# A change to a kernel

A Trainium2 kernel in raw Bass. Each change is traced through the code before it is run; then its result is given, and at the end why.

## The inputs

From the reference program:

~~~python
kernel_name = 'mk_dlrm_tower_d1_rec_r8_e5a876'
~~~

The reference program's inputs, by name, type and shape:

~~~text
dense_ctx: float32 [512, 16]
ids: int32 [512, 40]
tbl_0: float32 [1000, 16]
tbl_1: float32 [12500, 16]
tbl_2: float32 [125000, 16]
tbl_3: float32 [125000, 16]
tbl_4: float32 [1250, 16]
tbl_5: float32 [125000, 16]
tbl_6: float32 [12500, 16]
tbl_7: float32 [1000, 16]
tbl_8: float32 [125000, 16]
tbl_9: float32 [12500, 16]
tbl_10: float32 [1000, 16]
tbl_11: float32 [12500, 16]
tbl_12: float32 [125000, 16]
tbl_13: float32 [12500, 16]
tbl_14: float32 [1000, 16]
tbl_15: float32 [1250, 16]
tbl_16: float32 [1250, 16]
tbl_17: float32 [1250, 16]
tbl_18: float32 [125000, 16]
tbl_19: float32 [1250, 16]
tbl_20: float32 [12500, 16]
tbl_21: float32 [1000, 16]
tbl_22: float32 [12500, 16]
tbl_23: float32 [12500, 16]
tbl_24: float32 [1250, 16]
tbl_25: float32 [125000, 16]
tbl_26: float32 [12500, 16]
tbl_27: float32 [125000, 16]
tbl_28: float32 [12500, 16]
tbl_29: float32 [125000, 16]
tbl_30: float32 [1000, 16]
tbl_31: float32 [1000, 16]
tbl_32: float32 [1250, 16]
tbl_33: float32 [1250, 16]
tbl_34: float32 [1000, 16]
tbl_35: float32 [125000, 16]
tbl_36: float32 [125000, 16]
tbl_37: float32 [1250, 16]
tbl_38: float32 [1250, 16]
tbl_39: float32 [125000, 16]
W_top1: float32 [400, 512]
b_top1: float32 [512]
W_top2: float32 [512, 256]
b_top2: float32 [256]
W_top3: float32 [256, 1]
L0_rec_k0: float32 [128, 40, 40]
L0_rec_k1: float32 [128, 128, 40]
L0_rec_k2: float32 [128, 128, 40]
~~~

## The kernel

This version passes the check below.

~~~python
from contextlib import ExitStack
import concourse.bass as bass
from concourse import mybir
B, M, D, H = 512, 40, 16, 128
P = 128
BT = B // P
KB = P // D
NK = P // KB
DG = 4
GROUPS = NK // DG
COLS = DG * P
GB = DG * KB
SH = 3
LOW = 64
ROWS = SH * M
NPAIR = (M // 2 + 1) // SH
MB = COLS // H
NB = M // MB
NQ = DG * NB
READERS = ("VSVSVSVSVS", "VSVSSVSVSS")
OWNER = "".join(READERS[j % 2] for j in range(DG))
RANK = [OWNER[:q].count(OWNER[q]) for q in range(NQ)]
V_AT = [OWNER[:NB * j].count("V") for j in range(DG + 1)]
S_AT = [OWNER[:NB * j].count("S") for j in range(DG + 1)]
ADD_AT = [S_AT[j] - j for j in range(DG + 1)]
NV, NS, NADD = V_AT[DG], S_AT[DG], ADD_AT[DG]
SECOND_Q = (1, 4, 8, 11, 15, 18, 22)
PROD_Q = tuple(q + 1 for q in SECOND_Q)
HIGH_Q = tuple(q + 3 for q in SECOND_Q)
LOW_Q = tuple(q + 4 for q in SECOND_Q)
PAIR_Q = tuple(q + 8 for q in SECOND_Q)
HR = 3
X0_BLOCKS_Q = (2, 33, 1, 18)
GRAM_Q = ((), (), (5, 9, 13, 17, 21, 25, 30, 35), (2, 6, 10, 14, 22, 29, 37))
FIRST_K = (0, 0, 0, len(GRAM_Q[2]))
LAST_GRAM_Q = 9
LAYER2_Q, LAYER2_STEPS = 12, 24
MLP1_Q, MLP2_Q, MLP3_Q = (3, 5, 7, 9), (15, 17), 23
X0_COLS_Q = (28, 29, 31, 32)
X0_OUT_Q = (29, 31, 33, 35)
SR = next(r for r in range(8, NADD + 1) if NADD % r == 0)
REDUCE_Q = 5
GATHER_AT = (0, 10, 22, 34, M)
GW = KB * M + KB
F1, F2 = 512, 256
ND = 16
O1, O2 = F1 // P, F2 // P
F32 = mybir.dt.float32
F32R = mybir.dt.float32r
I32 = mybir.dt.int32
ALU = mybir.AluOpType
ACT = mybir.ActivationFunctionType
AX = mybir.AxisListType
def build(nc, ids, tables, dense_t, k0a, k0b, k1, k2, w1, w1d, b1, w2, b2, w3, ident_in, mask_in, select_in, out):
    with ExitStack() as ctx:
        def sb(name, shape, dt=F32):
            return ctx.enter_context(nc.sbuf_tensor(name, shape, dt))
        def sem(name):
            return ctx.enter_context(nc.semaphore(name))
        pairs_hi = sb("pairs_hi", [ROWS, NPAIR * H], F32R)
        pairs_lo = sb("pairs_lo", [ROWS, NPAIR * H], F32R)
        select = sb("select", [LOW + M, (NPAIR + 1) * ROWS], F32R)
        k1_hi = sb("k1_hi", [H, M * H], F32R)
        k1_lo = sb("k1_lo", [H, M * H], F32R)
        k2_sb = sb("k2_sb", [H, M * H])
        w1_sb = sb("w1_sb", [P, 3, F1])
        w2_sb = sb("w2_sb", [P, O1, F2])
        w3_sb = sb("w3_sb", [P, O2])
        b1_sb = sb("b1_sb", [P, O1])
        b2_sb = sb("b2_sb", [P, O2])
        ident = sb("ident", [P, P])
        mask = sb("mask", [P, KB])
        idx = sb("idx", [P, M], I32)
        emb = sb("emb", [P, M * D])
        x0_g = sb("x0_g", [P, NK, M])
        x0_rep = sb("x0_rep", [ROWS, COLS])
        x0_and_dense = sb("x0_and_dense", [LOW + ND, P * D])
        x0_t = x0_and_dense[0:M, :]
        x0_split = sb("x0_split", [LOW + M, COLS], F32R)
        prod = sb("prod", [ROWS, 2, COLS])
        prod_hi = sb("prod_hi", [ROWS, HR, COLS], F32R)
        prod_lo = sb("prod_lo", [ROWS, HR, COLS], F32R)
        x1_sb = sb("x1_sb", [H, COLS])
        x1_hi = sb("x1_hi", [H, COLS], F32R)
        x1_lo = sb("x1_lo", [H, COLS], F32R)
        z0_sb = sb("z0_sb", [H, P])
        z0_mlp = sb("z0_mlp", [H, P])
        scaled = sb("scaled", [P, SR, COLS])
        sums = sb("sums", [P, DG, 2 * MB, H])
        x2_k = sb("x2_k", [P, NK, H])
        blocks = sb("blocks", [P, 2, DG, GW])
        gram = sb("gram", [H, NK, GW])
        z1_sb = sb("z1_sb", [H, P])
        z2_sb = sb("z2_sb", [H, P])
        h1_sb = sb("h1_sb", [P, O1, P])
        h2_sb = sb("h2_sb", [P, O2, P])
        y_sb = sb("y_sb", [1, P])
        w1d_sb = x0_and_dense[LOW:LOW + ND, 0:F1]
        dense_sb = x0_and_dense[LOW:LOW + ND, F1:F1 + P]
        pairs_b = prod[:].rearrange("p a c -> p (a c)")[:, 0:NPAIR * H]
        scaled_flat = scaled[:].rearrange("p a c -> p (a c)")
        select_stage = scaled_flat[0:LOW + M, 0:(NPAIR + 1) * ROWS]
        pairs = scaled_flat[0:ROWS, (NPAIR + 1) * ROWS:(NPAIR + 1) * ROWS + NPAIR * H]
        k1_stage = gram[:].rearrange("h k w -> h (k w)")[:, 0:M * H]
        ps = [ctx.enter_context(nc.psum_tensor(n, [P, COLS], F32))
              for n in ("ps_yv0", "ps_yv1", "ps_ys0", "ps_ys1", "ps_s0", "ps_s1", "ps_x1", "ps_tail")]
        ps_yv, ps_ys, ps_s, ps_x1, ps_tail = ps[0:2], ps[2:4], ps[4:6], ps[6], ps[7]
        idx_in = sem("idx_in")
        small_in = sem("small_in")
        k1_in = sem("k1_in")
        late_in = sem("late_in")
        gathered = sem("gathered")
        pairs_ready = sem("pairs_ready")
        halves_ready = sem("halves_ready")
        split_zeroed = sem("split_zeroed")
        k1h_ready = sem("k1h_ready")
        k1l_ready = sem("k1l_ready")
        blocks_zeroed = sem("blocks_zeroed")
        blocks_init = sem("blocks_init")
        x0_full = sem("x0_full")
        x0t_ready = sem("x0t_ready")
        x0h_ready = sem("x0h_ready")
        x0l_ready = sem("x0l_ready")
        rep_full = sem("rep_full")
        rep_ready = sem("rep_ready")
        shift_full = sem("shift_full")
        prod_ready = sem("prod_ready")
        prodh_ready = sem("prodh_ready")
        prodl_ready = sem("prodl_ready")
        pair_mm = sem("pair_mm")
        x1_ready = sem("x1_ready")
        x1h_ready = sem("x1h_ready")
        x1l_ready = sem("x1l_ready")
        yv_full = sem("yv_full")
        ys_full = sem("ys_full")
        mac_done = sem("mac_done")
        scaled_ready = sem("scaled_ready")
        pool_added = sem("pool_added")
        x2_ready = sem("x2_ready")
        x0g_full = sem("x0g_full")
        x0g_ready = sem("x0g_ready")
        blocks_in = (sem("even_blocks_in"), sem("odd_blocks_in"))
        gram_full = sem("gram_full")
        gram_ready = sem("gram_ready")
        z0_ready = sem("z0_ready")
        z0_copied = sem("z0_copied")
        z1_ready = sem("z1_ready")
        z2_full = sem("z2_full")
        z2_ready = sem("z2_ready")
        dense_in = sem("dense_in")
        h1_full = sem("h1_full")
        h1_ready = sem("h1_ready")
        h2_full = sem("h2_full")
        h2_ready = sem("h2_ready")
        y_full = sem("y_full")
        y_ready = sem("y_ready")
        y_stored = sem("y_stored")
        emb_v = emb[:].rearrange("p (m d) -> p m d", d=D)
        gram_v = gram[:, :, 0:KB * M].rearrange("h k (b m) -> h k b m", b=KB)
        x0t_v = x0_t.rearrange("m (k d b) -> m d k b", k=NK, d=D)
        out_v = out.rearrange("(t b) o -> t (o b)", t=BT)
        block = ctx.enter_context(nc.Block())
        @block.sync
        def _(sp):
            for dst, src in ((ident, ident_in), (mask, mask_in)):
                sp.dma_start(dst[:], src).then_inc(small_in, 16)
            for dst, src in ((pairs, k0a), (pairs_b, k0b), (select_stage, select_in)):
                sp.dma_start(dst, src).then_inc(small_in, 16)
            sp.dma_start(k1_stage, k1).then_inc(k1_in, 16)
            for dst, src in ((k2_sb, k2), (w1_sb, w1), (w2_sb, w2), (w3_sb, w3),
                             (b1_sb, b1), (b2_sb, b2)):
                sp.dma_start(dst[:], src).then_inc(late_in, 16)
            sp.dma_start(w1d_sb, w1d).then_inc(late_in, 16)
            def lay_blocks(g, dq):
                sp.wait_ge(x0g_ready, g + 1)
                sp.nop(nofuse=True)
                if isinstance(g, int) and g < 2:
                    sp.wait_ge(blocks_init, 1)
                else:
                    sp.wait_ge(gram_full, (g - 1) * DG)
                    sp.nop(nofuse=True)
                xv = x0_g[:, dq * DG:(dq + 1) * DG, :]
                for i in range(KB):
                    rows = slice(i, P, KB)
                    sp.dma_start(blocks[rows, dq % 2, :, i * M:(i + 1) * M], xv[rows]).then_inc(blocks_in[dq % 2], 16)
            def load_dense(t):
                sp.dma_start(dense_sb, dense_t[:, bass.ds(t * P, P)]).then_inc(dense_in, 16)
            def store_y(t):
                sp.wait_ge(y_ready, t + 1)
                sp.nop(nofuse=True)
                sp.dma_start(out_v[bass.ds(t, 1), :], y_sb[:]).then_inc(y_stored, 16)
                sp.wait_ge(y_stored, 16 * (t + 1))
                sp.nop(nofuse=True)
            def iteration(bt, tail):
                lay_blocks(bt * GROUPS, 0)
                lay_blocks(bt * GROUPS + 1, 1)
                if tail:
                    store_y(bt - 1)
                load_dense(bt)
                lay_blocks(bt * GROUPS + 2, 2)
                lay_blocks(bt * GROUPS + 3, 3)
            iteration(0, False)
            with sp.Fori(1, BT) as bt:
                iteration(bt, True)
            store_y(BT - 1)
        @block.tensor
        def _(pe):
            def x0_columns(t, c):
                if c == 0:
                    pe.wait_ge(gathered, (t + 1) * M * 16)
                    pe.nop(nofuse=True)
                    if not (isinstance(t, int) and t == 0):
                        pe.wait_ge(prod_ready, t * GROUPS * NPAIR)
                        pe.nop(nofuse=True)
                elif c >= 2:
                    pe.wait_ge(x0t_ready, t * GROUPS + c - 1)
                    pe.nop(nofuse=True)
                for i in range(D // GROUPS):
                    ins = pe.transpose(ps_s[c % 2][0:M, i * P:(i + 1) * P], emb_v[:, :, c * (D // GROUPS) + i],
                                       ident[:])
                ins.then_inc(x0_full, 1)
            def first_fields(L):
                if not (isinstance(L, int) and L == 0):
                    pe.wait_ge(prod_ready, L * NPAIR)
                pe.wait_ge(x0l_ready, L + 1)
                pe.matmul(ps_s[0][0:ROWS, :], select[:, 0:ROWS], x0_split[:],
                          start=True, stop=True).then_inc(rep_full, 1)
            def second_fields(L, t):
                if t == 1:
                    pe.wait_ge(rep_ready, L + 1)
                elif t > 1:
                    pe.wait_ge(prod_ready, L * NPAIR + t - 1)
                pe.matmul(ps_s[(t + 1) % 2][0:ROWS, :], select[:, (t + 1) * ROWS:(t + 2) * ROWS], x0_split[:],
                          start=True, stop=True).then_inc(shift_full, 1)
            def pair_matmul(L, t):
                if t == 0:
                    pe.wait_ge(x1_ready, L)
                pe.wait_ge(prodl_ready, L * NPAIR + t + 1)
                ks = slice(t * H, (t + 1) * H)
                pe.matmul(ps_x1[:], pairs_hi[:, ks], prod_hi[:, t % HR, :], start=(t == 0), stop=False)
                pe.matmul(ps_x1[:], pairs_lo[:, ks], prod_hi[:, t % HR, :], start=False, stop=False)
                pe.matmul(ps_x1[:], pairs_hi[:, ks], prod_lo[:, t % HR, :],
                          start=False, stop=(t == NPAIR - 1)).then_inc(pair_mm, 1)
            def bank(g, q):
                j, n, e = q // NB, q % NB, RANK[q]
                if n == 0:
                    pe.wait_ge(x1l_ready, g * DG + j + 1)
                if not (isinstance(g, int) and g == 0 and e < 2):
                    if OWNER[q] == "V":
                        pe.wait_ge(mac_done, (g * NV + e - 1) * MB)
                    else:
                        pe.wait_ge(scaled_ready, g * NS + e - 1)
                y, full = (ps_yv, yv_full) if OWNER[q] == "V" else (ps_ys, ys_full)
                hi, lo = x1_hi[:, j * P:(j + 1) * P], x1_lo[:, j * P:(j + 1) * P]
                ks = slice(n * COLS, (n + 1) * COLS)
                pe.matmul(y[e % 2][:], hi, k1_hi[:, ks], start=True, stop=False)
                pe.matmul(y[e % 2][:], hi, k1_lo[:, ks], start=False, stop=False)
                pe.matmul(y[e % 2][:], lo, k1_hi[:, ks], start=False, stop=True).then_inc(full, 1)
            def gram_block(t, k):
                n = t * NK + k
                pe.wait_ge(x2_ready, n + 1)
                if k % DG == 0:
                    pe.wait_ge(blocks_in[k // DG % 2], 16 * KB * (t * (GROUPS // 2) + k // DG // 2 + 1))
                if not (isinstance(n, int) and n == 0):
                    pe.wait_ge(gram_ready, n)
                pe.matmul(ps_tail[:, 0:GW], x2_k[:, k, :], blocks[:, k // DG % 2, k % DG, :],
                          start=True, stop=True).then_inc(gram_full, 1)
            def x0_blocks(g, t, dq):
                if dq == 0:
                    pe.wait_ge(x0t_ready, (t + 1) * GROUPS)
                    pe.nop(nofuse=True)
                for j in range(DG):
                    k = dq * DG + j
                    ins = pe.transpose(ps_tail[:, j * M:(j + 1) * M], x0_t[:, k * P:(k + 1) * P], ident[0:M, 0:M])
                ins.then_inc(x0g_full, 1)
            def layer2(t, m0, m1):
                if m0 == 0:
                    pe.wait_ge(gram_ready, (t + 1) * NK)
                for m in range(m0, m1):
                    ins = pe.matmul(ps_tail[:, 0:P].rearrange("o (k b) -> o k b", k=NK), k2_sb[:, m * H:(m + 1) * H],
                                    gram_v[:, :, :, m], start=(m == 0), stop=(m == M - 1))
                if m1 == M:
                    ins.then_inc(z2_full, 1)
            def mlp1(t, o):
                if o == 0:
                    pe.wait_ge(z2_ready, t + 1)
                    pe.wait_ge(z1_ready, t + 1)
                    pe.wait_ge(z0_copied, t + 1)
                    pe.wait_ge(dense_in, 16 * (t + 1))
                dst = ps_tail[:, o * P:(o + 1) * P]
                fs = slice(o * P, (o + 1) * P)
                pe.matmul(dst, w1_sb[:, 0, fs], z0_mlp[:], start=True, stop=False)
                pe.matmul(dst, w1_sb[:, 1, fs], z1_sb[:], start=False, stop=False)
                pe.matmul(dst, w1d_sb[:, fs], dense_sb, start=False, stop=False)
                ins = pe.matmul(dst, w1_sb[:, 2, fs], z2_sb[:], start=False, stop=True)
                if o == O1 - 1:
                    ins.then_inc(h1_full, 1)
            def mlp2(t, o):
                if o == 0:
                    pe.wait_ge(h1_ready, t + 1)
                for i in range(O1):
                    ins = pe.matmul(ps_tail[:, o * P:(o + 1) * P], w2_sb[:, i, o * P:(o + 1) * P],
                                    h1_sb[:, i, :], start=(i == 0), stop=(i == O1 - 1))
                if o == O2 - 1:
                    ins.then_inc(h2_full, 1)
            def mlp3(t):
                pe.wait_ge(h2_ready, t + 1)
                for i in range(O2):
                    ins = pe.matmul(ps_tail[0:1, 0:P], w3_sb[:, i:i + 1], h2_sb[:, i, :],
                                    start=(i == 0), stop=(i == O2 - 1))
                ins.then_inc(y_full, 1)
            def iteration(bt, tail, more):
                for dq in range(GROUPS):
                    g = bt * GROUPS + dq
                    L = g + 1
                    ahead = more or dq < GROUPS - 1
                    for q in range(NQ):
                        bank(g, q)
                        if ahead and q == 0:
                            first_fields(L)
                        if ahead and q in SECOND_Q:
                            second_fields(L, SECOND_Q.index(q))
                        if ahead and q in PAIR_Q:
                            pair_matmul(L, PAIR_Q.index(q))
                        if more and dq == GROUPS - 2 and q in X0_COLS_Q:
                            x0_columns(bt + 1, X0_COLS_Q.index(q))
                        if ahead and q == X0_BLOCKS_Q[dq]:
                            if dq == 0:
                                if tail:
                                    pe.wait_ge(gram_ready, bt * NK - 1)
                                else:
                                    pe.wait_ge(x0g_ready, 1)
                            elif dq == 1:
                                if tail:
                                    pe.wait_ge(y_ready, bt)
                                else:
                                    pe.wait_ge(x0g_ready, g + 1)
                            elif dq == 2:
                                pe.wait_ge(x0g_ready, g + 1)
                            else:
                                pe.wait_ge(gram_ready, bt * NK + GRAM_Q[dq].index(q) if q in GRAM_Q[dq] else
                                           bt * NK + FIRST_K[dq] + sum(p < q for p in GRAM_Q[dq]))
                            pe.nop(nofuse=True)
                            x0_blocks(L, bt + (dq + 1) // GROUPS, (dq + 1) % GROUPS)
                        if tail and dq == 0 and q == LAST_GRAM_Q:
                            pe.wait_ge(x0g_ready, g + 2)
                            gram_block(bt - 1, NK - 1)
                        if q in GRAM_Q[dq]:
                            if dq == 2 and q == GRAM_Q[dq][0] or ahead and dq == 3 and q == min(p for p in GRAM_Q[dq] if p > X0_BLOCKS_Q[dq]):
                                pe.wait_ge(x0g_ready, g + 2)
                            gram_block(bt, FIRST_K[dq] + GRAM_Q[dq].index(q))
                        if tail and dq == 0 and 0 <= q - LAYER2_Q < LAYER2_STEPS:
                            a = q - LAYER2_Q
                            layer2(bt - 1, a * M // LAYER2_STEPS, (a + 1) * M // LAYER2_STEPS)
                        if tail and dq == 1 and q in MLP1_Q:
                            mlp1(bt - 1, MLP1_Q.index(q))
                        if tail and dq == 1 and q in MLP2_Q:
                            mlp2(bt - 1, MLP2_Q.index(q))
                        if tail and dq == 1 and q == MLP3_Q:
                            mlp3(bt - 1)
            pe.wait_ge(small_in, 16 * 5)
            for c in range(GROUPS):
                x0_columns(0, c)
            x0_blocks(0, 0, 0)
            pe.wait_ge(halves_ready, 3)
            first_fields(0)
            second_fields(0, 0)
            second_fields(0, 1)
            for t in range(NPAIR):
                if t + 2 < NPAIR:
                    second_fields(0, t + 2)
                pair_matmul(0, t)
            pe.wait_ge(k1l_ready, 1)
            iteration(0, False, True)
            pe.wait_ge(late_in, 16 * 7)
            with pe.Fori(1, BT - 1) as bt:
                iteration(bt, True, True)
            iteration(BT - 1, True, False)
            t = BT - 1
            gram_block(t, NK - 1)
            layer2(t, 0, M)
            for o in range(O1):
                mlp1(t, o)
            for o in range(O2):
                mlp2(t, o)
            mlp3(t)
        @block.vector
        def _(dve):
            def macs(g, dq, q):
                j, n, e = q // NB, q % NB, RANK[q]
                dve.wait_ge(yv_full, g * NV + e + 1)
                for i in range(MB):
                    acc = sums[:, j, i, :]
                    y = ps_yv[e % 2][:, i * H:(i + 1) * H]
                    s = x0_g[:, dq * DG + j, n * MB + i:n * MB + i + 1]
                    if e == V_AT[j]:
                        ins = dve.tensor_scalar(acc, y, s, None, ALU.mult)
                    else:
                        dve.wait_ge(mac_done, (g * NV + e - 1) * MB + i + 1)
                        ins = dve.scalar_tensor_tensor(out=acc, in0=y, scalar=s, in1=acc, op0=ALU.mult, op1=ALU.add)
                    ins.then_inc(mac_done, 1)
            def reduce_x2(g, k):
                j = k % DG
                dve.wait_ge(mac_done, (g * NV + V_AT[j + 1]) * MB)
                dve.wait_ge(pool_added, g * NADD + ADD_AT[j + 1])
                if not (isinstance(g, int) and g < GROUPS):
                    dve.wait_ge(gram_full, (g - GROUPS) * DG + j + (2 if k == NK - 1 else 1))
                dve.tensor_reduce(x2_k[:, k, :], sums[:, j].rearrange("p s o -> p o s"),
                                  AX.X, ALU.add).then_inc(x2_ready, 1)
            def product(L, t):
                dve.wait_ge(shift_full, L * NPAIR + t + 1)
                if t == 0:
                    dve.wait_ge(rep_ready, L + 1)
                if t < 2:
                    dve.wait_ge(prodl_ready, L * NPAIR)
                else:
                    dve.wait_ge(prodl_ready, L * NPAIR + t - 1)
                dve.tensor_tensor(prod[:, t % 2, :], ps_s[(t + 1) % 2][0:ROWS, :], x0_rep[:],
                                  ALU.mult).then_inc(prod_ready, 1)
            def product_low(L, t):
                n = L * NPAIR + t
                dve.wait_ge(prodh_ready, n + 1)
                dve.tensor_tensor(prod_lo[:, t % HR, :], prod[:, t % 2, :], prod_hi[:, t % HR, :].bitcast(F32),
                                  ALU.subtract).then_inc(prodl_ready, 1)
            def x0_low(L, dq):
                dve.wait_ge(x0h_ready, L + 1)
                dve.tensor_tensor(x0_split[LOW:LOW + M, :], x0_t[:, dq * COLS:(dq + 1) * COLS],
                                  x0_split[0:M, :].bitcast(F32), ALU.subtract).then_inc(x0l_ready, 1)
            def x1_low(L, j0, j1):
                dve.wait_ge(x1h_ready, L * DG + j1)
                cs = slice(j0 * P, j1 * P)
                dve.tensor_tensor(x1_lo[:, cs], x1_sb[:, cs], x1_hi[:, cs].bitcast(F32),
                                  ALU.subtract).then_inc(x1l_ready, j1 - j0)
            def z0_sum(bt, g, dq):
                dve.wait_ge(x1_ready, g + 1)
                if dq == 0 and not (isinstance(bt, int) and bt == 0):
                    dve.wait_ge(z0_copied, bt)
                dve.tensor_reduce(z0_sb[:, dq * GB:(dq + 1) * GB].rearrange("h (k b) -> h k b", k=DG),
                                  x1_sb[:].rearrange("h (k d b) -> h k b d", k=DG, d=D),
                                  AX.X, ALU.add).then_inc(z0_ready, 1)
            def iteration(bt, more):
                for dq in range(GROUPS):
                    g = bt * GROUPS + dq
                    L = g + 1
                    ahead = more or dq < GROUPS - 1
                    dve.wait_ge(x0g_ready, g + 1)
                    for q in range(NQ):
                        if OWNER[q] == "V":
                            macs(g, dq, q)
                        if q == 2:
                            x1_low(g, DG - 1, DG)
                        if ahead and q in PROD_Q:
                            product(L, PROD_Q.index(q))
                        if ahead and q in LOW_Q:
                            product_low(L, LOW_Q.index(q))
                        if q % NB == REDUCE_Q and q > NB:
                            reduce_x2(g, dq * DG + q // NB - 1)
                        if q == REDUCE_Q and not (isinstance(g, int) and g == 0):
                            reduce_x2(g - 1, (dq * DG - 1) % NK)
                        if q == 30:
                            z0_sum(bt, g, dq)
                        if q == 36 and ahead:
                            x1_low(L, 0, DG - 1)
                        if q == (38 if dq == GROUPS - 2 else 34) and (more or dq < GROUPS - 2):
                            x0_low(L + 1, (dq + 2) % GROUPS)
            dve.memset(x0_split[:].bitcast(F32), 0.0).then_inc(split_zeroed, 1)
            dve.memset(blocks[:], 0.0).then_inc(blocks_zeroed, 1)
            dve.wait_ge(small_in, 16 * 5)
            dve.tensor_tensor(pairs, pairs, pairs_b, ALU.add).then_inc(pairs_ready, 1)
            dve.wait_ge(blocks_zeroed, 1)
            dve.tensor_copy(blocks[:].rearrange("p a j w -> p (a j) w")[:, :, KB * M:GW],
                            mask[:].unsqueeze(1).to_broadcast([P, 2 * DG, KB])).then_inc(blocks_init, 1)
            dve.wait_ge(k1h_ready, 1)
            dve.tensor_tensor(k1_lo[:], k1_stage, k1_hi[:].bitcast(F32), ALU.subtract).then_inc(k1l_ready, 1)
            dve.wait_ge(halves_ready, 2)
            dve.tensor_tensor(pairs_lo[:], pairs, pairs_hi[:].bitcast(F32), ALU.subtract).then_inc(halves_ready, 1)
            x0_low(0, 0)
            product(0, 0)
            for t in range(NPAIR):
                if t + 1 < NPAIR:
                    product(0, t + 1)
                product_low(0, t)
            x0_low(1, 1)
            x1_low(0, 0, DG - 1)
            iteration(0, True)
            with dve.Fori(1, BT - 1) as bt:
                iteration(bt, True)
            iteration(BT - 1, False)
            reduce_x2(BT * GROUPS - 1, NK - 1)
        @block.scalar
        def _(act):
            def scale_bank(g, dq, q):
                j, n, e = q // NB, q % NB, RANK[q]
                act.wait_ge(ys_full, g * NS + e + 1)
                first = e == S_AT[j]
                if first:
                    dst = sums[:, j, MB:2 * MB, :].rearrange("p s o -> p (s o)")
                    if not (isinstance(g, int) and g == 0):
                        act.wait_ge(x2_ready, (g - 1) * DG + j + 1)
                else:
                    add = ADD_AT[j] + e - S_AT[j] - 1
                    dst = scaled[:, add % SR, :]
                    if not (isinstance(g, int) and g == 0 and add < SR):
                        act.wait_ge(pool_added, g * NADD + add - SR + 1)
                for i in range(MB):
                    ins = act.activation(dst[:, i * H:(i + 1) * H], ps_ys[e % 2][:, i * H:(i + 1) * H], ACT.Copy,
                                         scale=x0_g[:, dq * DG + j, n * MB + i:n * MB + i + 1])
                ins.then_inc(scaled_ready, 1)
            def x0_out(t, c):
                act.wait_ge(x0_full, t * GROUPS + c + 1)
                if c == 0 and not (isinstance(t, int) and t == 0):
                    act.wait_ge(x0g_full, t * GROUPS)
                    act.wait_ge(x0l_ready, t * GROUPS)
                n = D // GROUPS
                act.activation(x0t_v[:, c * n:(c + 1) * n], ps_s[c % 2][0:M, :].rearrange("m (d k b) -> m d k b", d=n, k=NK),
                               ACT.Copy).then_inc(x0t_ready, 1)
            def x0_high(L, t, dq):
                act.wait_ge(x0t_ready, (t + 1) * GROUPS)
                if not (isinstance(L, int) and L == 0):
                    act.wait_ge(shift_full, L * NPAIR)
                act.activation(x0_split[0:M, :], x0_t[:, dq * COLS:(dq + 1) * COLS], ACT.Copy).then_inc(x0h_ready, 1)
            def x0g_out(g, t, dq):
                act.wait_ge(x0g_full, g + 1)
                if not (isinstance(g, int) and g < GROUPS):
                    act.wait_ge(mac_done, (g - GROUPS + 1) * NV * MB)
                    act.wait_ge(scaled_ready, (g - GROUPS + 1) * NS)
                    act.wait_ge(blocks_in[dq % 2], 16 * KB * ((t - 1) * (GROUPS // 2) + dq // 2 + 1))
                act.activation(x0_g[:, dq * DG:(dq + 1) * DG, :].rearrange("p k m -> p (k m)"), ps_tail[:, 0:DG * M],
                               ACT.Copy).then_inc(x0g_ready, 1)
            def replicas_out(L):
                act.wait_ge(rep_full, L + 1)
                act.wait_ge(prod_ready, L * NPAIR)
                act.activation(x0_rep[:], ps_s[0][0:ROWS, :], ACT.Copy).then_inc(rep_ready, 1)
            def product_high(L, t):
                n = L * NPAIR + t
                act.wait_ge(prod_ready, n + 1)
                if t < HR:
                    act.wait_ge(pair_mm, L * NPAIR)
                else:
                    act.wait_ge(pair_mm, n - HR + 1)
                act.activation(prod_hi[:, t % HR, :], prod[:, t % 2, :], ACT.Copy).then_inc(prodh_ready, 1)
            def x1_out(L):
                act.wait_ge(pair_mm, (L + 1) * NPAIR)
                act.wait_ge(z0_ready, L)
                act.wait_ge(x1l_ready, L * DG)
                act.activation(x1_sb[:], ps_x1[:], ACT.Copy).then_inc(x1_ready, 1)
            def x1_high(L, j0, j1):
                act.wait_ge(x1_ready, L + 1)
                if not (isinstance(L, int) and L == 0):
                    act.wait_ge(ys_full, (L - 1) * NS + S_AT[j1])
                cs = slice(j0 * P, j1 * P)
                act.activation(x1_hi[:, cs], x1_sb[:, cs], ACT.Copy).then_inc(x1h_ready, j1 - j0)
            def gram_out(t, k):
                act.wait_ge(gram_full, t * NK + k + 1)
                act.activation(gram[:, k, :], ps_tail[:, 0:GW], ACT.Copy).then_inc(gram_ready, 1)
            def z0_out(t):
                act.wait_ge(z0_ready, (t + 1) * GROUPS)
                if not (isinstance(t, int) and t == 0):
                    act.wait_ge(h1_full, t)
                act.activation(z0_mlp[:], z0_sb[:], ACT.Copy).then_inc(z0_copied, 1)
            def z1_out(t):
                act.wait_ge(gram_ready, (t + 1) * NK)
                act.activation(z1_sb[:].rearrange("h (k b) -> h k b", k=NK), gram[:, :, KB * M:GW],
                               ACT.Copy).then_inc(z1_ready, 1)
            def z2_out(t):
                act.wait_ge(z2_full, t + 1)
                act.activation(z2_sb[:], ps_tail[:, 0:P], ACT.Copy).then_inc(z2_ready, 1)
            def relu(t, full, ready, dst, bias, n):
                act.wait_ge(full, t + 1)
                for o in range(n):
                    ins = act.activation(dst[:, o, :], ps_tail[:, o * P:(o + 1) * P], ACT.Relu, bias=bias[:, o:o + 1])
                ins.then_inc(ready, 1)
            def y_out(t):
                act.wait_ge(y_full, t + 1)
                act.activation(y_sb[:], ps_tail[0:1, 0:P], ACT.Copy).then_inc(y_ready, 1)
            def iteration(bt, tail, more):
                for dq in range(GROUPS):
                    g = bt * GROUPS + dq
                    L = g + 1
                    ahead = more or dq < GROUPS - 1
                    act.wait_ge(x0g_ready, g + 1)
                    for q in range(NQ):
                        if OWNER[q] == "S":
                            scale_bank(g, dq, q)
                        if q == 1:
                            x1_high(g, DG - 1, DG)
                            if ahead:
                                replicas_out(L)
                        if ahead and q in HIGH_Q:
                            product_high(L, HIGH_Q.index(q))
                        if ahead and q == X0_BLOCKS_Q[dq] + 2:
                            x0g_out(L, bt + (dq + 1) // GROUPS, (dq + 1) % GROUPS)
                        if q - 2 in GRAM_Q[dq]:
                            gram_out(bt, FIRST_K[dq] + GRAM_Q[dq].index(q - 2))
                        if dq == GROUPS - 1 and q == 34:
                            z0_out(bt)
                        if tail and dq == 0 and q == LAST_GRAM_Q + 2:
                            gram_out(bt - 1, NK - 1)
                            z1_out(bt - 1)
                        if tail and dq == 0 and q == LAYER2_Q + LAYER2_STEPS + 1:
                            z2_out(bt - 1)
                        if tail and dq == 1 and q == MLP1_Q[-1] + 2:
                            relu(bt - 1, h1_full, h1_ready, h1_sb, b1_sb, O1)
                        if tail and dq == 1 and q == MLP2_Q[-1] + 2:
                            relu(bt - 1, h2_full, h2_ready, h2_sb, b2_sb, O2)
                        if tail and dq == 1 and q == MLP3_Q + 2:
                            y_out(bt - 1)
                        if more and dq == GROUPS - 2 and q in X0_OUT_Q:
                            x0_out(bt + 1, X0_OUT_Q.index(q))
                        if q == 33 and ahead:
                            x1_out(L)
                            x1_high(L, 0, DG - 1)
                        if q == (37 if dq == GROUPS - 2 else 31) and (more or dq < GROUPS - 2):
                            x0_high(L + 1, bt + (dq + 2) // GROUPS, (dq + 2) % GROUPS)
            act.wait_ge(small_in, 16 * 5)
            act.activation(select[:], select_stage, ACT.Copy).then_inc(halves_ready, 1)
            act.wait_ge(pairs_ready, 1)
            act.activation(pairs_hi[:], pairs, ACT.Copy).then_inc(halves_ready, 1)
            act.wait_ge(k1_in, 16)
            act.activation(k1_hi[:], k1_stage, ACT.Copy).then_inc(k1h_ready, 1)
            for c in range(GROUPS):
                x0_out(0, c)
            act.wait_ge(split_zeroed, 1)
            x0_high(0, 0, 0)
            x0g_out(0, 0, 0)
            replicas_out(0)
            for t in range(NPAIR):
                product_high(0, t)
            x0_high(1, 0, 1)
            x1_out(0)
            x1_high(0, 0, DG - 1)
            act.wait_ge(halves_ready, 3)
            act.wait_ge(late_in, 16 * 7)
            iteration(0, False, True)
            with act.Fori(1, BT - 1) as bt:
                iteration(bt, True, True)
            iteration(BT - 1, True, False)
            t = BT - 1
            gram_out(t, NK - 1)
            z1_out(t)
            z2_out(t)
            relu(t, h1_full, h1_ready, h1_sb, b1_sb, O1)
            relu(t, h2_full, h2_ready, h2_sb, b2_sb, O2)
            y_out(t)
        @block.gpsimd
        def _(pool):
            def gathers(t, f0, f1):
                for f in range(f0, f1):
                    pool.indirect_dma_start(emb[:, f * D:(f + 1) * D], None, tables[f],
                                            bass.IndirectOffsetOnAxis(ap=idx[:, f:f + 1], axis=0)).then_inc(gathered, 16)
            def load_idx(t):
                pool.wait_ge(gathered, t * M * 16)
                pool.nop(nofuse=True)
                pool.dma_start(idx[:], ids[bass.ds(t * P, P), :]).then_inc(idx_in, 16)
            def may_gather(t):
                pool.wait_ge(idx_in, 16 * (t + 1))
                pool.nop(nofuse=True)
                pool.wait_ge(x0_full, t * GROUPS)
                pool.nop(nofuse=True)
            def group(bt, dq, fetch):
                g = bt * GROUPS + dq
                far = dq == GROUPS - 1
                f0, f1 = GATHER_AT[(dq + 1) % GROUPS], GATHER_AT[(dq + 1) % GROUPS + 1]
                at = 3 if dq == GROUPS - 2 else 6
                if fetch and far:
                    load_idx(bt + 2)
                for j in range(DG):
                    dst = sums[:, j, MB:2 * MB, :].rearrange("p s o -> p (s o)")
                    for e in range(1, S_AT[j + 1] - S_AT[j]):
                        slot = ADD_AT[j] + e - 1
                        pool.wait_ge(scaled_ready, g * NS + S_AT[j] + e + 1)
                        if e > 1:
                            pool.wait_ge(pool_added, g * NADD + slot)
                        pool.tensor_tensor(dst, dst, scaled[:, slot % SR, :],
                                           ALU.add).then_inc(pool_added, 1)
                        if fetch and far and slot == 5:
                            may_gather(bt + 2)
                        f = f0 + slot - at
                        if fetch and f0 <= f < f1:
                            gathers(bt + 2 if far else bt + 1, f, f + 1)
            pool.dma_start(idx[:], ids[0:P, :]).then_inc(idx_in, 16)
            pool.wait_ge(idx_in, 16)
            gathers(0, 0, M)
            load_idx(1)
            may_gather(1)
            gathers(1, 0, GATHER_AT[1])
            for dq in range(GROUPS - 1):
                group(0, dq, True)
            with pool.Fori(0, BT - 2) as bt:
                group(bt, GROUPS - 1, True)
                for dq in range(GROUPS - 1):
                    group(bt + 1, dq, True)
            group(BT - 2, GROUPS - 1, False)
            for dq in range(GROUPS):
                group(BT - 1, dq, False)
def select_rows(np):
    i, j = np.tile(np.arange(M), SH), np.repeat(np.arange(SH), M)
    fields = np.concatenate([(i - NPAIR * j) % M] + [(i + t) % M for t in range(NPAIR)])
    out = np.zeros((LOW + M, fields.size), np.float32)
    for at in (0, LOW):
        out[at + fields, np.arange(fields.size)] = 1.0
    return out
def kernel(**inputs):
    import numpy as np
    from concourse import bacc
    from concourse.bass_utils import run_bass_kernel_spmd
    a = {k: np.asarray(v) for k, v in inputs.items()}
    k0 = a["L0_rec_k0"]
    i, j = np.tile(np.arange(M), SH), np.repeat(np.arange(SH), M)
    h = (i - NPAIR * j) % M
    lay_a, lay_b = [], []
    for t in range(NPAIR):
        shift, m = NPAIR * j + t, (i + t) % M
        lay_a.append(k0[:, h, m].T)
        twice = np.isin(shift, (0, M // 2))
        lay_b.append(np.where(twice[:, None], np.zeros((), k0.dtype), k0[:, m, h].T))
    arrays = {
        "ids": a["ids"],
        "dense_t": np.ascontiguousarray(a["dense_ctx"].T),
        "k0a": np.ascontiguousarray(np.concatenate(lay_a, axis=1)),
        "k0b": np.ascontiguousarray(np.concatenate(lay_b, axis=1)),
        "k1": np.ascontiguousarray(a["L0_rec_k1"].transpose(1, 2, 0)).reshape(H, M * H),
        "k2": np.ascontiguousarray(a["L0_rec_k2"].transpose(1, 2, 0)).reshape(H, M * H),
        "w1": np.ascontiguousarray(a["W_top1"][:3 * P].reshape(3, P, F1).transpose(1, 0, 2)),
        "w1d": np.ascontiguousarray(a["W_top1"][3 * P:]),
        "b1": np.ascontiguousarray(a["b_top1"].reshape(O1, P).T),
        "w2": np.ascontiguousarray(a["W_top2"].reshape(O1, P, F2).transpose(1, 0, 2)),
        "b2": np.ascontiguousarray(a["b_top2"].reshape(O2, P).T),
        "w3": np.ascontiguousarray(a["W_top3"].reshape(O2, P).T),
        "ident_in": np.eye(P, dtype=np.float32),
        "select_in": select_rows(np),
        "mask_in": np.tile(np.eye(KB, dtype=np.float32), (D, 1)),
    }
    tables = {f"tbl_{f}": a[f"tbl_{f}"] for f in range(M)}
    nc = bacc.Bacc("TRN2", target_bir_lowering=False, num_devices=1)
    def dram(name, array):
        return nc.dram_tensor(name, array.shape, mybir.dt.from_np(array.dtype), kind="ExternalInput").ap()
    args = {name: dram(name, array) for name, array in arrays.items()}
    tabs = [dram(name, array) for name, array in tables.items()]
    out = nc.dram_tensor("out", [B, 1], F32, kind="ExternalOutput").ap()
    build(nc, tables=tabs, out=out, **args)
    r = run_bass_kernel_spmd(nc, [{**arrays, **tables}], core_ids=[0])
    return r.results[0]["out"]
~~~

## The check

Each version is built for the chip and then run in the instruction-level simulator with its race detector on. The run must end, and the outputs must be finite and agree with the reference within bounds. A version can fail by a data race, a semaphore race, a deadlock, NaN or inf, wrong values, a read of memory that it has not written, or a refusal by the build. The simulator fills memory that was never written with NaN and refuses most reads of bytes that still belong to an earlier tile. The race detector takes semaphore waits and drains, with what follows from them, as order. Queue order serves between TensorE's matmuls and transposes, except in the row-tile case below; on another engine it does not order a compute instruction's write after an earlier compute instruction's read, whatever the distance. It also counts as data races, when nothing orders them, two engines on one PSUM bank and 32-partition quadrant, reads included; two matmuls from different row tiles of one tiling mode into one bank and quadrant; and two Pool instructions in which different Q7 cores both read or both write the same 16 partitions, the cores being counted from each operand's start partition. A wait on an engine's compute instruction covers its earlier compute instructions. Most reads of SBUF or PSUM bytes last written under another tensor's name are refused, padding included.

## Change 1, to the kernel above

~~~diff
--- before.py
+++ after.py
@@ -17,6 +17,7 @@
 MB = COLS // H
 NB = M // MB
 NQ = DG * NB
+YR = 5
 READERS = ("VSVSVSVSVS", "VSVSSVSVSS")
 OWNER = "".join(READERS[j % 2] for j in range(DG))
 RANK = [OWNER[:q].count(OWNER[q]) for q in range(NQ)]
@@ -24,7 +25,7 @@
 S_AT = [OWNER[:NB * j].count("S") for j in range(DG + 1)]
 ADD_AT = [S_AT[j] - j for j in range(DG + 1)]
 NV, NS, NADD = V_AT[DG], S_AT[DG], ADD_AT[DG]
-SECOND_Q = (1, 4, 8, 11, 15, 18, 22)
+SECOND_Q = (2, 5, 8, 11, 15, 18, 22)
 PROD_Q = tuple(q + 1 for q in SECOND_Q)
 HIGH_Q = tuple(q + 3 for q in SECOND_Q)
 LOW_Q = tuple(q + 4 for q in SECOND_Q)
@@ -36,8 +37,8 @@
 LAST_GRAM_Q = 9
 LAYER2_Q, LAYER2_STEPS = 12, 24
 MLP1_Q, MLP2_Q, MLP3_Q = (3, 5, 7, 9), (15, 17), 23
-X0_COLS_Q = (28, 29, 31, 32)
-X0_OUT_Q = (29, 31, 33, 35)
+X0_COLS_Q = (26, 28, 30, 32)
+X0_OUT_Q = (27, 29, 31, 33)
 SR = next(r for r in range(8, NADD + 1) if NADD % r == 0)
 REDUCE_Q = 5
 GATHER_AT = (0, 10, 22, 34, M)
@@ -103,8 +104,8 @@
         pairs = scaled_flat[0:ROWS, (NPAIR + 1) * ROWS:(NPAIR + 1) * ROWS + NPAIR * H]
         k1_stage = gram[:].rearrange("h k w -> h (k w)")[:, 0:M * H]
         ps = [ctx.enter_context(nc.psum_tensor(n, [P, COLS], F32))
-              for n in ("ps_yv0", "ps_yv1", "ps_ys0", "ps_ys1", "ps_s0", "ps_s1", "ps_x1", "ps_tail")]
-        ps_yv, ps_ys, ps_s, ps_x1, ps_tail = ps[0:2], ps[2:4], ps[4:6], ps[6], ps[7]
+              for n in ("ps_y0", "ps_y1", "ps_y2", "ps_y3", "ps_y4", "ps_s", "ps_x1", "ps_tail")]
+        ps_y, ps_s, ps_x1, ps_tail = ps[0:YR], ps[YR], ps[YR + 1], ps[YR + 2]
         idx_in = sem("idx_in")
         small_in = sem("small_in")
         k1_in = sem("k1_in")
@@ -159,6 +160,7 @@
         gram_v = gram[:, :, 0:KB * M].rearrange("h k (b m) -> h k b m", b=KB)
         x0t_v = x0_t.rearrange("m (k d b) -> m d k b", k=NK, d=D)
         out_v = out.rearrange("(t b) o -> t (o b)", t=BT)
+        ps_first = (ps_s, *ps_y[0:3])
         block = ctx.enter_context(nc.Block())
         @block.sync
         def _(sp):
@@ -205,32 +207,33 @@
             store_y(BT - 1)
         @block.tensor
         def _(pe):
-            def x0_columns(t, c):
+            def x0_columns(t, c, banks=(ps_s,)):
                 if c == 0:
                     pe.wait_ge(gathered, (t + 1) * M * 16)
                     pe.nop(nofuse=True)
                     if not (isinstance(t, int) and t == 0):
                         pe.wait_ge(prod_ready, t * GROUPS * NPAIR)
                         pe.nop(nofuse=True)
-                elif c >= 2:
-                    pe.wait_ge(x0t_ready, t * GROUPS + c - 1)
+                elif c >= len(banks):
+                    pe.wait_ge(x0t_ready, t * GROUPS + c - len(banks) + 1)
                     pe.nop(nofuse=True)
                 for i in range(D // GROUPS):
-                    ins = pe.transpose(ps_s[c % 2][0:M, i * P:(i + 1) * P], emb_v[:, :, c * (D // GROUPS) + i],
+                    ins = pe.transpose(banks[c % len(banks)][0:M, i * P:(i + 1) * P], emb_v[:, :, c * (D // GROUPS) + i],
                                        ident[:])
                 ins.then_inc(x0_full, 1)
             def first_fields(L):
                 if not (isinstance(L, int) and L == 0):
                     pe.wait_ge(prod_ready, L * NPAIR)
                 pe.wait_ge(x0l_ready, L + 1)
-                pe.matmul(ps_s[0][0:ROWS, :], select[:, 0:ROWS], x0_split[:],
+                pe.matmul(ps_s[0:ROWS, :], select[:, 0:ROWS], x0_split[:],
                           start=True, stop=True).then_inc(rep_full, 1)
-            def second_fields(L, t):
-                if t == 1:
+            def second_fields(L, t, banks=(ps_s,)):
+                n = len(banks)
+                if t == 0:
                     pe.wait_ge(rep_ready, L + 1)
-                elif t > 1:
-                    pe.wait_ge(prod_ready, L * NPAIR + t - 1)
-                pe.matmul(ps_s[(t + 1) % 2][0:ROWS, :], select[:, (t + 1) * ROWS:(t + 2) * ROWS], x0_split[:],
+                elif t >= n:
+                    pe.wait_ge(prod_ready, L * NPAIR + t - n + 1)
+                pe.matmul(banks[t % n][0:ROWS, :], select[:, (t + 1) * ROWS:(t + 2) * ROWS], x0_split[:],
                           start=True, stop=True).then_inc(shift_full, 1)
             def pair_matmul(L, t):
                 if t == 0:
@@ -245,17 +248,24 @@
                 j, n, e = q // NB, q % NB, RANK[q]
                 if n == 0:
                     pe.wait_ge(x1l_ready, g * DG + j + 1)
-                if not (isinstance(g, int) and g == 0 and e < 2):
-                    if OWNER[q] == "V":
-                        pe.wait_ge(mac_done, (g * NV + e - 1) * MB)
-                    else:
-                        pe.wait_ge(scaled_ready, g * NS + e - 1)
-                y, full = (ps_yv, yv_full) if OWNER[q] == "V" else (ps_ys, ys_full)
+                before = RANK[q - YR] + 1
+                if q >= YR and OWNER[q - YR] == "V":
+                    pe.wait_ge(mac_done, (g * NV + before) * MB)
+                elif q >= YR:
+                    pe.wait_ge(scaled_ready, g * NS + before)
+                elif isinstance(g, int) and g == 0:
+                    if q == 0:
+                        pe.wait_ge(prod_ready, NPAIR)
+                elif OWNER[q - YR] == "V":
+                    pe.wait_ge(mac_done, ((g - 1) * NV + before) * MB)
+                else:
+                    pe.wait_ge(scaled_ready, (g - 1) * NS + before)
+                y, full = ps_y[q % YR], yv_full if OWNER[q] == "V" else ys_full
                 hi, lo = x1_hi[:, j * P:(j + 1) * P], x1_lo[:, j * P:(j + 1) * P]
                 ks = slice(n * COLS, (n + 1) * COLS)
-                pe.matmul(y[e % 2][:], hi, k1_hi[:, ks], start=True, stop=False)
-                pe.matmul(y[e % 2][:], hi, k1_lo[:, ks], start=False, stop=False)
-                pe.matmul(y[e % 2][:], lo, k1_hi[:, ks], start=False, stop=True).then_inc(full, 1)
+                pe.matmul(y[:], hi, k1_hi[:, ks], start=True, stop=False)
+                pe.matmul(y[:], hi, k1_lo[:, ks], start=False, stop=False)
+                pe.matmul(y[:], lo, k1_hi[:, ks], start=False, stop=True).then_inc(full, 1)
             def gram_block(t, k):
                 n = t * NK + k
                 pe.wait_ge(x2_ready, n + 1)
@@ -360,15 +370,15 @@
                             mlp3(bt - 1)
             pe.wait_ge(small_in, 16 * 5)
             for c in range(GROUPS):
-                x0_columns(0, c)
+                x0_columns(0, c, ps_first)
             x0_blocks(0, 0, 0)
             pe.wait_ge(halves_ready, 3)
             first_fields(0)
-            second_fields(0, 0)
-            second_fields(0, 1)
+            for t in range(3):
+                second_fields(0, t, ps_first)
             for t in range(NPAIR):
-                if t + 2 < NPAIR:
-                    second_fields(0, t + 2)
+                if t + 3 < NPAIR:
+                    second_fields(0, t + 3, ps_first)
                 pair_matmul(0, t)
             pe.wait_ge(k1l_ready, 1)
             iteration(0, False, True)
@@ -391,7 +401,7 @@
                 dve.wait_ge(yv_full, g * NV + e + 1)
                 for i in range(MB):
                     acc = sums[:, j, i, :]
-                    y = ps_yv[e % 2][:, i * H:(i + 1) * H]
+                    y = ps_y[q % YR][:, i * H:(i + 1) * H]
                     s = x0_g[:, dq * DG + j, n * MB + i:n * MB + i + 1]
                     if e == V_AT[j]:
                         ins = dve.tensor_scalar(acc, y, s, None, ALU.mult)
@@ -407,7 +417,7 @@
                     dve.wait_ge(gram_full, (g - GROUPS) * DG + j + (2 if k == NK - 1 else 1))
                 dve.tensor_reduce(x2_k[:, k, :], sums[:, j].rearrange("p s o -> p o s"),
                                   AX.X, ALU.add).then_inc(x2_ready, 1)
-            def product(L, t):
+            def product(L, t, banks=(ps_s,)):
                 dve.wait_ge(shift_full, L * NPAIR + t + 1)
                 if t == 0:
                     dve.wait_ge(rep_ready, L + 1)
@@ -415,7 +425,7 @@
                     dve.wait_ge(prodl_ready, L * NPAIR)
                 else:
                     dve.wait_ge(prodl_ready, L * NPAIR + t - 1)
-                dve.tensor_tensor(prod[:, t % 2, :], ps_s[(t + 1) % 2][0:ROWS, :], x0_rep[:],
+                dve.tensor_tensor(prod[:, t % 2, :], banks[t % len(banks)][0:ROWS, :], x0_rep[:],
                                   ALU.mult).then_inc(prod_ready, 1)
             def product_low(L, t):
                 n = L * NPAIR + t
@@ -475,10 +485,10 @@
             dve.wait_ge(halves_ready, 2)
             dve.tensor_tensor(pairs_lo[:], pairs, pairs_hi[:].bitcast(F32), ALU.subtract).then_inc(halves_ready, 1)
             x0_low(0, 0)
-            product(0, 0)
+            product(0, 0, ps_first)
             for t in range(NPAIR):
                 if t + 1 < NPAIR:
-                    product(0, t + 1)
+                    product(0, t + 1, ps_first)
                 product_low(0, t)
             x0_low(1, 1)
             x1_low(0, 0, DG - 1)
@@ -503,16 +513,16 @@
                     if not (isinstance(g, int) and g == 0 and add < SR):
                         act.wait_ge(pool_added, g * NADD + add - SR + 1)
                 for i in range(MB):
-                    ins = act.activation(dst[:, i * H:(i + 1) * H], ps_ys[e % 2][:, i * H:(i + 1) * H], ACT.Copy,
+                    ins = act.activation(dst[:, i * H:(i + 1) * H], ps_y[q % YR][:, i * H:(i + 1) * H], ACT.Copy,
                                          scale=x0_g[:, dq * DG + j, n * MB + i:n * MB + i + 1])
                 ins.then_inc(scaled_ready, 1)
-            def x0_out(t, c):
+            def x0_out(t, c, banks=(ps_s,)):
                 act.wait_ge(x0_full, t * GROUPS + c + 1)
                 if c == 0 and not (isinstance(t, int) and t == 0):
                     act.wait_ge(x0g_full, t * GROUPS)
                     act.wait_ge(x0l_ready, t * GROUPS)
                 n = D // GROUPS
-                act.activation(x0t_v[:, c * n:(c + 1) * n], ps_s[c % 2][0:M, :].rearrange("m (d k b) -> m d k b", d=n, k=NK),
+                act.activation(x0t_v[:, c * n:(c + 1) * n], banks[c % len(banks)][0:M, :].rearrange("m (d k b) -> m d k b", d=n, k=NK),
                                ACT.Copy).then_inc(x0t_ready, 1)
             def x0_high(L, t, dq):
                 act.wait_ge(x0t_ready, (t + 1) * GROUPS)
@@ -530,7 +540,7 @@
             def replicas_out(L):
                 act.wait_ge(rep_full, L + 1)
                 act.wait_ge(prod_ready, L * NPAIR)
-                act.activation(x0_rep[:], ps_s[0][0:ROWS, :], ACT.Copy).then_inc(rep_ready, 1)
+                act.activation(x0_rep[:], ps_s[0:ROWS, :], ACT.Copy).then_inc(rep_ready, 1)
             def product_high(L, t):
                 n = L * NPAIR + t
                 act.wait_ge(prod_ready, n + 1)
@@ -619,7 +629,7 @@
             act.wait_ge(k1_in, 16)
             act.activation(k1_hi[:], k1_stage, ACT.Copy).then_inc(k1h_ready, 1)
             for c in range(GROUPS):
-                x0_out(0, c)
+                x0_out(0, c, ps_first)
             act.wait_ge(split_zeroed, 1)
             x0_high(0, 0, 0)
             x0g_out(0, 0, 0)
~~~

### Trace

1. Hunks in order.
 - `YR = 5` is added.
 - `SECOND_Q` starts 2, 5 instead of 1, 4, so PROD, HIGH, LOW and PAIR shift with it.
 - `X0_COLS_Q` and `X0_OUT_Q` move to 26, 28, 30, 32 and 27, 29, 31, 33.
 - The eight PSUM banks are now five `ps_y`, one `ps_s`, `ps_x1`, `ps_tail`.
 - `ps_first` is `ps_s` plus `ps_y[0:3]`.
 - `x0_columns`, `first_fields`, `second_fields`, `product`, `x0_out` and `replicas_out` use `banks` or the single `ps_s`, with altered waits.
 - `bank`, `macs` and `scale_bank` address `ps_y[q % YR]`; `bank` gets new waits on `mac_done`, `scaled_ready` and `prod_ready`.
 - The prologues pass `ps_first`.

2. Constants. MB = 4, NB = 10, NQ = 40. V per row is 5, 4, 5, 4, so NV = 18; S is 5, 6, 5, 6, so NS = 22. Since 40 is a multiple of 5, bank `q % YR` continues across groups: q = 0 of group g follows q = 35 of group g-1. The PSUM total stays at eight banks of 2 KiB.

3. Does `bank` wait for the right reader? `before = RANK[q - YR] + 1` with q = 7 looks at q = 2 (V, rank 1): `mac_done` >= (18g + 2)*4, the count after rank 1's fourth mac. With q = 6 it looks at q = 1 (S, rank 0): `scaled_ready` >= 22g + 1, right. With q = 0 the index is -5, q = 35, `"VSVSSVSVSS"[5]` = V, rank 5+4+5+2 = 16: `mac_done` >= ((g-1)*18 + 17)*4, again that bank's last read. With q = 39 the reader is q = 34 (S). Every reuse is held by its own reader's count, and a V reader and an S reader of one bank are separated by the PE write between them.

4. In group 0, `q == 0` waits `prod_ready` >= 7, and q = 1..4 wait for nothing. `ps_y[0:3]` were used by prologue transposes and by `second_fields`. The last DVE reads are products, covered by 7. The ACT reads by `x0_out` come earlier: `first_fields(0)` waits `x0l_ready` >= 1, which follows `x0h_ready`, which follows `x0t_ready` >= 4. `ps_y[3]` and `ps_y[4]` are fresh. In group 1 `isinstance(g, int)` holds but g is not 0, so the (g-1) branch runs with group 0's counts.

5. Prologue transposes. With four banks, c = 0..3 go to `ps_s`, `ps_y0`, `ps_y1`, `ps_y2`; `elif c >= len(banks)` never fires. ACT reads bank c after `x0_full` >= c + 1 while PE writes another bank.

6. Prologue pairs. t = 0 writes `ps_s` after `rep_ready` >= 1, so `replicas_out` has read it. t = 1..3 write `ps_y0..2`, whose ACT readers are closed in step 4. t = 4 reuses `ps_s` after `prod_ready` >= 1, t = 5 after 2, t = 6 after 3; product t reads `banks[t % 4]`, so these are exact. The new `rep_ready` wait at t = 0: ACT reaches `replicas_out(0)` after `x0_high` and `x0g_out`, which need `x0_blocks(0,0,0)`, issued before, and `rep_full`, issued before. There is no cycle. The loop `second_fields(0, t + 3)` waits for product t - 1, while the DVE does product t+1 ahead of low t; pair t waits low t. This advances.

7. Steady use of the single `ps_s`. `first_fields(L)` waits `prod_ready` >= 7L, so all earlier products have read. `second_fields(L,0)` waits `rep_ready` >= L + 1, the ACT read. For t >= 1 it waits `prod_ready` >= 7L + t, product t-1's read. `product` reads after `shift_full` >= 7L + t + 1. Writer and reader alternate, so PE and DVE or ACT never meet in the bank.

8. Does `x0_columns` collide with these? In dq = 2, c = 0 at q = 26 waits `prod_ready` >= 28(bt+1), which is all seven products of L = 4bt + 3, the last at DVE q = 23. c = 1 waits `x0t_ready` >= 4t + 1, c = 3 waits 4t + 3: each previous `x0_out` has read. The remaining question is c = 3 against `first_fields` in dq = 3, where L = 4(bt+1) and `prod_ready` says nothing about ACT. The wait `x0l_ready` >= L + 1 answers: that increment is `x0_low` at DVE q = 38 of dq = 2, after `x0_high` at ACT q = 37, which waited `x0t_ready` >= (t+1)*4. All four reads are ordered.

9. Earlier `x0_out`: at q = 27 it overwrites `x0_t`. It waits `x0g_full` >= 4(bt+1), reached by `x0_blocks` at q = 1 of dq = 2, and `x0l_ready` >= 4(bt+1), reached at dq = 1 q = 34. So the PE, DVE and (through `x0h_ready`) ACT reads of the old `x0_t` have ended.

10. Could the earlier column read starve on gathers? PE at q = 26 needs `gathered` >= 640(t+1). In dq = 2 Pool issues fields 34..39 at slots 3..8; slot 8 needs `scaled_ready` 22g + 11, the S bank at q = 19, already issued by PE. No cycle.

11. Deadlock through the shifted pair schedule. PROD = 3, 6, 9, 12, 16, 19, 23; HIGH = 5, 8, 11, 14, 18, 21, 25; LOW = 6, 9, 12, 15, 19, 22, 26; PAIR = 10, 13, 16, 19, 23, 26, 30.
 - PE q = 2 waits `replicas_out` at ACT q = 1, which needs `first_fields` from PE q = 0 and bank 1.
 - PE q = 5 waits product 0 at DVE q = 3.
 - Product 2 at 9 needs low 0 at 6; product 3 at 12 needs low 1 at 9; product 6 at 23 needs low 4 at 19.
 - High 3 at 14 needs pair 0 at PE 10; high 6 at 25 needs pair 3 at 19.
 - `x1_out` at ACT 33 still needs pair 6 at PE 30.
 PE bank q waits readers only at q - 5, and those readers' other waits point to PE positions no later than their own q. No loop forms.

12. Column waits: PE 28 waits ACT 27, 30 waits 29, 32 waits 31, and ACT's earlier duties at those q depend on lower PE positions. This closes too.

13. Other buffers. `prod`'s two slots remain held by `prodl_ready`, and `prod_hi` by `pair_mm`. `x0_rep` is overwritten after `prod_ready` >= 7L. `x0_split` is overwritten after `shift_full`, whose increments follow `first_fields` on PE. `x1_hi` relies on `ys_full` counts, and every row still ends with an S bank.

14. Row tiles: matmuls into `ps_s` and `ps_y` contract over 104 or 128 rows from row 0, so there is one row tile throughout. Operands are unchanged in kind: TensorE writes fp32 PSUM, and each DVE product takes one PSUM input, as the Trainium skill's PSUM page requires.

15. Weighing: no fault was found. The riskiest new access is `first_fields` overwriting `ps_s` after the fourth `x0_out`, closed by `pe.wait_ge(x0l_ready, L + 1)`; next is the wrapped `OWNER[q - YR]`, whose counts match. The forecast is a pass.

Verdict before the run: it passes the check (chance of passing: 92 in 100).

### Result

The version passed the check.

## Why change 1 passed

A near version deadlocked:

~~~text
DeadlockException: Deadlock detected!
simulate(): machine quiescent with 10 timeline(s) still parked — deadlock:
  Core 0: ACT waits for PE, PE waits for ACT.
  The program has branches, so an instruction said to be still to come may never run.
  Core 0: ACT is stuck at I-7825 (EventSemaphore, just before kernel.py:516): ys_full (Sem127) is 59 and must be >= 60. PE I-913 (Matmult, kernel.py:268) would add 1, but comes 7 instructions after I-905, where PE is stuck; 204 more instructions would add to it.
[cut]
~~~

From that version to this one:

~~~diff
--- before.py
+++ after.py
@@ -39,5 +39,5 @@
 MLP1_Q, MLP2_Q, MLP3_Q = (3, 5, 7, 9), (15, 17), 23
 X0_COLS_Q = (26, 28, 30, 32)
-X0_OUT_Q = (29, 31, 33, 35)
+X0_OUT_Q = (27, 29, 31, 33)
 SR = next(r for r in range(8, NADD + 1) if NADD % r == 0)
 REDUCE_Q = 5
~~~

With one `ps_s` bank, PE must wait for ACT between column transposes: `x0_columns` for c = 1 runs at q = 28 and waits `x0t_ready` >= 4t + 1. The place most easily broken is where ACT issues the matching `x0_out`. `X0_OUT_Q = (27, 29, 31, 33)` keeps it right. ACT calls `scale_bank` before `x0_out` at the same q, and q = 27 is an S bank, so the latest PE bank that ACT needs there is bank 27, issued before q = 28. Likewise PE 30 follows ACT 29, and PE 32 follows ACT 31.

The near version had `X0_OUT_Q = (29, 31, 33, 35)`. Its first `x0_out` stood behind `scale_bank` at q = 29, also S. In group 2, `RANK[29]` is 5 + 6 + 4 = 15, so that call waits `ys_full` >= 2*22 + 15 + 1 = 60, the number in the message. PE issues bank 29 only after q = 28, where it is held at `x0t_ready` >= 5. The message says PE waits for ACT without naming that semaphore, but between banks 27 and 29 the only other PE wait on ACT is bank 28's `scaled_ready` for the S bank at q = 23, which ACT at q = 29 has passed. The value 59 fits bank 27 as the last S bank issued.

The deciding rule comes from the code: each engine runs its stream in order, so the wait at PE 28 may depend only on ACT work fed by earlier banks. The message confirms the cycle.

On a chip. No chip run of this version is shown, and a pass in the simulator leaves that open.

The trace in hindsight. The forecast was right. Step 12 decided it: PE 28 on ACT 27, 30 on 29 and 32 on 31, with ACT's earlier duties fed by lower PE positions. The near version's run shows the loop that this excludes. Step 15 names `first_fields` and the wrapped `OWNER[q - YR]` as the riskiest places; both counts hold on recount, and the near run broke at the columns that step 12 had closed. The pass settles, for the simulator, the bank reuse of steps 3 to 8 and the gather order of step 10. No step rested on left-out lines.

To carry over. When a change cuts a rotating PSUM buffer to one bank, check that each drain the producer now waits for sits in the consumer's stream before any wait on work the producer issues only after that point, counting the consumer's own waits at the same slot.
